# A change to a kernel

A Trainium2 kernel in raw Bass. Each change is traced through the code before it is run; then its result is given, and at the end why.

## The inputs

From the reference program:

~~~python
kernel_name = 'mk_seq_preln_d1_jaxref_r4_6d8ef3'
~~~

The reference program's inputs, by name, type and shape:

~~~text
L0_attn_x: float32 [8, 512, 512]
L0_attn_Wq: float32 [512, 512]
L0_attn_Wk: float32 [128, 512]
L0_attn_Wv: float32 [128, 512]
L0_attn_memory: float32 [128, 128]
L0_attn_memory_norm: float32 [128, 1]
L0_attn_memory_weight: float32 [1]
L0_ffn_router_w: float32 [16, 512]
L0_ffn_e_bias: float32 [16]
L0_ffn_gate_up_proj: float32 [16, 384, 512]
L0_ffn_down_proj: float32 [16, 512, 192]
L0_ffn_shared_gate_w: float32 [192, 512]
L0_ffn_shared_up_w: float32 [192, 512]
L0_ffn_shared_down_w: float32 [512, 192]
~~~

## The kernel

This version passes the check below. Parts that the changes do not touch are left out, as marked.

~~~python
from contextlib import ExitStack
import numpy as np
import concourse.bass as bass
from concourse import mybir
ALU = mybir.AluOpType
ACT = mybir.ActivationFunctionType
F32 = mybir.dt.float32
BF16 = mybir.dt.bfloat16
U32 = mybir.dt.uint32
I32 = mybir.dt.int32
AX_X = mybir.AxisListType.X
P = 128
D = 512
DC = D // P
SEQ = 512
NQ = 4
NH = 8
DH = 16
UT = 256
EPS = 1e-5
E = 16
K = 4
I = 192
IR = I - P
EARLY = 16
PARTS = 3
RW = 529
CW = D
TOK = D + E
ROWS = 6 * DH
MROWS = 2
MEM = 3
# ... lines 33 to 36 left out
def attention(nc, T, io, shared, keep, scratch):
    x, wq, wk, wv, memory, memory_norm, memory_weight, router_w, e_bias = io
    NU = T // UT
    ctx = ExitStack()
    def sb(name, shape, dt=F32):
        return ctx.enter_context(nc.sbuf_tensor(name, shape, dt))
    def sem(name):
        return ctx.enter_context(nc.semaphore(name))
    w_sb = sb("w_sb", [P, DC, D + 2 * P])
# ... lines 46 to 48 left out
    identb = sb("identb", [P, P], BF16)
    before = sb("before", [P, P], BF16)
# ... lines 51 to 57 stand in the diff
    mv = sb("mv", [P, 2, 2])
    rs = sb("rs", [P, 4, 2])
    qf = sb("qf", [P, NQ + 1, UT])
    rest = sb("rest", [P, NQ + 1, UT])
    parts = sb("parts", [P, NQ + 1, PARTS, UT], BF16)
    sg = sb("sg", [P, NQ, UT])
# ... lines 64 to 70 stand in the diff
    prob = sb("prob", [P, 4, NQ, SEQ])
    mx = sb("mx", [P, 2, 16])
    mb = sb("mb", [P, 2, 2, 16], BF16)
# ... lines 74 to 80 stand in the diff
    tokf = sb("tokf", [P, 2])
    xn2T = sb("xn2T", [P, DC, UT])
    stats2 = sb("stats2", [P, 2, 6])
    mv2 = sb("mv2", [P, 2, 2])
    rs2 = sb("rs2", [P, 4, 2])
    rt = sb("rt", [P, 3, 2, E])
# ... lines 87 to 89 left out
    mk = sb("mk", [P, 2, K, E])
    mw = sb("mw", [P, 2, K, E])
    mkb = sb("mkb", [P, 2, E], BF16)
    wk4 = sb("wk4", [P, 3, 2, K])
    rk = sb("rk", [P, 2, 2, E])
    slotf = sb("slotf", [P, 2, K])
    slot_now = sb("slot_now", [P, 2, K], U32)
# ... lines 97 to 99 left out
    ps_misc = ctx.enter_context(nc.psum_tensor("ps_misc", [P, SEQ], F32))
    misc_b = ps_misc[:, :].bitcast(BF16)
    identf, iota16, iotap, ebase, cnt, zero = (keep[k] for k in ("identf", "iota16", "iotap", "ebase", "cnt", "zero"))
    QK, XM, SUM, XN2, XS = (scratch[k] for k in ("QK", "XM", "SUM", "XN2", "XS"))
    X2 = SUM[0][0:T].rearrange("(u t p) d -> u t p d", t=2, p=P)
    s_w = sem("s_weights")
    s_ws = sem("s_shared_expert_weights")
    s_eb = sem("s_router_weights")
    s_const = sem("s_constants")
# ... lines 109 to 115 stand in the diff
    s_rstd = sem("s_rstd")
    s_xn = sem("s_xn")
    s_xnTp = sem("s_xnT_in_psum")
    s_xnT = sem("s_xnT")
    s_proj = sem("s_proj_in_psum")
    s_qf = sem("s_qkv_in_sbuf")
    s_v = sem("s_v")
    s_eq = sem("s_exp_q")
# ... lines 124 to 129 stand in the diff
    s_rn = sem("s_mem_norm_steps")
    s_amp = sem("s_mem_in_psum")
    s_am = sem("s_mem_read")
    s_xa = sem("s_x_added")
    s_rl = sem("s_relu_q")
    s_xmst = sem("s_xm_stored")
# ... lines 136 to 145 left out
    s_vs = sem("s_vs")
# ... lines 147 to 149 left out
    s_rec = sem("s_o_reciprocal")
    s_o = sem("s_o")
# ... lines 152 to 158 stand in the diff
    s_bn2 = sem("s_bn2")
    s_mv2 = sem("s_mean_var2")
    s_rst2 = sem("s_rstd2_steps")
    s_rstd2 = sem("s_rstd2")
    s_xn2 = sem("s_xn2")
    s_xn2Tp = sem("s_xn2T_in_psum")
    s_xn2T = sem("s_xn2T")
    s_lg = sem("s_logits")
    s_el = sem("s_exp_logits")
    s_rt = sem("s_router_steps")
# ... lines 169 to 174 stand in the diff
    s_plg = sem("s_pool_gate")
    s_dvg = sem("s_dve_gate")
# ... lines 177 to 216 stand in the diff
    block = ctx.enter_context(nc.Block())
    @block.sync
    def _(sp):
        def wait(s, n):
            sp.wait_ge(s, n)
# ... lines 222 to 231 stand in the diff
            if k == 0:
                wait(s_qk, QK_DMAS * 2 * (b // 2) + 2 * QK_DMAS)
            src = QK[bass.ds(b, 1), k]
            q = src[:, 0:NQ].rearrange("o q r t -> (o r) q t")
            kk = src[:, NQ].rearrange("o r t -> (o r) t")
            for to, n in ((0, 3), (3, 2), (5, 1)):
                sp.dma_start(qs[to * DH:(to + n) * DH, k], q[0:n * DH]).then_inc(s_stage[k], 16)
            for to, part in enumerate((0, 0, 0, 1, 1, 2)):
                sp.dma_start(ks[to * DH:(to + 1) * DH, k], kk[part * DH:(part + 1) * DH]).then_inc(s_stage[k], 16)
        def max_rows(g, k):
            wait(s_mT, g + 1)
            for part in range(MROWS):
# ... lines 244 to 291 stand in the diff
        sp.dma_start(iotap[:], scratch["c_iotap"]).then_inc(s_const, 16)
        sp.dma_start(rest[:, 0, 0:P], scratch["c_before"]).then_inc(s_const, 16)
        sp.dma_start(gate[:, 0:1], memory_weight.partition_broadcast(P)).then_inc(s_const, 16)
        sp.dma_start(w_sb[:, :, 0:D], wq).then_inc(s_w, 16)
        sp.dma_start(w_sb[:, :, D:D + P], wk).then_inc(s_w, 16)
        sp.dma_start(w_sb[:, :, D + P:], wv).then_inc(s_w, 16)
        sp.dma_start(mem_sb[:, 0:P], memory).then_inc(s_w, 16)
        sp.dma_start(mem_sb[:, P:P + 1], memory_norm).then_inc(s_w, 16)
        sp.dma_start(rw_sb[:], router_w).then_inc(s_eb, 16)
        sp.dma_start(eb_sb[:], e_bias.partition_broadcast(P)).then_inc(s_eb, 16)
        sp.dma_start(ebase[:], scratch["c_ebase"]).then_inc(s_eb, 16)
        for k in ("sgu", "sdn", "sdnr"):
# ... lines 304 to 310 stand in the diff
            pool.wait_ge(s, n)
            pool.sem_inc(s_plg, 1)
        def copy(out, in_):
            return pool.tensor_scalar(out, in_, 1.0, 0.0, ALU.mult, ALU.add)
        pool.memset(zero[:], 0.0).then_inc(s_zero, 1)
        pool.memset(half[:], -0.5).then_inc(s_cstp, 1)
        pool.memset(vs[:], 0.0).then_inc(s_cstp, 1)
# ... lines 318 to 327 left out
        def rstd(u, mv_, rs_, ready, steps, done):
            wait(ready, 2 * u + 2)
            var = mv_[:, :, 1]
            pool.tensor_scalar(rs_[:, 0, :], var, 1.0, EPS, ALU.mult, ALU.add).then_inc(steps, 1)
            wait(steps, 5 * u + 1)
            pool.tensor_tensor(rs_[:, 1, :], rs_[:, 0, :], half[:], ALU.pow).then_inc(steps, 1)
            wait(steps, 5 * u + 2)
            pool.tensor_tensor(rs_[:, 2, :], rs_[:, 0, :], rs_[:, 1, :], ALU.mult).then_inc(steps, 1)
            wait(steps, 5 * u + 3)
            pool.tensor_tensor(rs_[:, 2, :], rs_[:, 2, :], rs_[:, 1, :], ALU.mult).then_inc(steps, 1)
            wait(steps, 5 * u + 4)
# ... lines 339 to 355 stand in the diff
            for h in range(NH):
# ... lines 357 to 389 stand in the diff
            for t in range(2):
                for j in range(K):
                    at = slot_now[:, t, j:j + 1]
# ... lines 393 to 412 stand in the diff
                        stage_v(b, k, g)
                    at(8 * k + p)
        clear_sums()
        phases(body, lambda: prologue(of_a), lambda: epilogue(of_c))
        pool.wait_ge(s_sct, (NU - 1) * 2 * K * 16)
        pool.wait_ge(s_clear, 16 * 3)
    @block.scalar
    def _(act):
# ... lines 421 to 462 stand in the diff
                               ACT.Copy).then_inc(s_xn2T, 1)
            def exp_logits():
# ... lines 465 to 473 stand in the diff
                    act.wait_ge(s_sc, n + 1)
                    if q == 0 and not (isinstance(g, int) and g < 3):
                        act.wait_ge(s_pv, 4 * g + s - 11)
                    act.activation(prob[:, s, q], ps_exp[:, q % 2], ACT.Exp, scale=SCALE).then_inc(s_exp, 1)
# ... lines 478 to 501 left out
    def _(dve):
# ... lines 503 to 521 left out
        dve.sem_inc(s_misc, 1)
        dve.wait_ge(s_w, 16 * 5)
        dve.tensor_scalar(mem_sb[:, 0:P], mem_sb[:, 0:P], gate[:, 1:2], None, ALU.mult).then_inc(s_memw, 1)
        def gated(s, n):
            dve.wait_ge(s, n)
            dve.sem_inc(s_dvg, 1)
        def stats_of(u, t, src, st, mv_, bn, done):
            dve.bn_stats(st[:, t], src).then_inc(bn, 1)
# ... lines 530 to 580 stand in the diff
                link(dve.tensor_tensor(rt[:, 2], rt[:, 1], eb_sb[:, :].unsqueeze(1).to_broadcast([P, 2, E]), ALU.add), 3)
            def best():
                for t in range(2):
                    link(dve.max(top8[:, t], rt[:, 2, t]), 4 + t)
                for t in range(2):
                    link(dve.max_index(idx8[:, t], top8[:, t], rt[:, 2, t]), 6 + t)
            def chosen():
                link(dve.tensor_copy(idxf[:], idx8[:, :, 0:K]), 8)
# ... lines 589 to 625 stand in the diff
                if not (isinstance(g, int) and g < 3):
                    dve.wait_ge(s_mTp, g - 2)
                dve.tensor_scalar(mb[:, j, 0], mx[:, j], -1.0, None, ALU.mult).then_inc(s_mh, 1)
                dve.wait_ge(s_mh, g)
                dve.scalar_tensor_tensor(mb[:, j, 1], mx[:, j], -1.0, mb[:, j, 0], ALU.mult, ALU.subtract).then_inc(s_mb, 1)
            def maxima(g, k, s, p):
                dve.wait_ge(s_maxp, 8 * g + 2 * s + p + 1)
                dve.tensor_reduce(mx[:, k % 2, 4 * s + 2 * p:4 * s + 2 * p + 2], ps_max[:, p], AX_X,
                                  ALU.max).then_inc(s_maxd, 1)
            def o_out(g, k):
                v = ps_misc[:, :].rearrange("p (n e) -> p n e", e=32)
                dve.wait_ge(s_otp, g - 2)
                dve.reciprocal(rec[:, :].unsqueeze(2), v[:, :, DH:DH + 1]).then_inc(s_rec, 1)
# ... lines 639 to 645 stand in the diff
                    for half_ in range(2):
                        p = 2 * s + half_
# ... lines 648 to 656 left out
    def _(pe):
        pe.wait_ge(s_const, 16 * 5)
        pe.wait_ge(s_cst, 5)
        last_use = []
# ... lines 661 to 663 left out
        def set_free(s, n):
            last_use[:] = [(s, n)]
        def transposes(src, t, ready, n, done):
            pe.wait_ge(ready, n)
            for i in range(DC):
# ... lines 669 to 682 stand in the diff
                                       w_sb[:, i, D + P:D + 2 * P], start=(i == 0), stop=(i == DC - 1))
                mm.then_inc(s_proj, 1)
                set_free(s_v, a + 1)
            def a_q(j, part):
                steps = [(q, i) for q in range(2) for i in range(DC)]
                if part == 0:
                    free_misc()
                for q, i in steps[(0, 3, 6)[part]:(3, 6, 8)[part]]:
                    o = (2 * j + q) * P
                    mm = pe.matmul(ps_misc[:, q * UT:(q + 1) * UT], w_sb[:, i, o:o + P], xnT[:, i], start=(i == 0),
                                   stop=(i == DC - 1))
                if part == 2:
                    mm.then_inc(s_proj, 1)
                    set_free(s_qf, 3 * a + (3, 2)[j])
            def a_k(part):
                if part == 0:
                    free_misc()
                    if isinstance(a, int) and a == 0:
                        pe.wait_ge(s_w, 16 * 5)
                    pe.wait_ge(s_xnT, 2 * a + 2)
                for i in (0, 1) if part == 0 else (2, 3):
                    mm = pe.matmul(ps_misc[:, 0:UT], w_sb[:, i, D:D + P], xnT[:, i], start=(i == 0), stop=(i == DC - 1))
                if part == 1:
                    mm.then_inc(s_proj, 1)
                    set_free(s_qf, 3 * a + 1)
            def a_mem(n):
# ... lines 709 to 727 stand in the diff
                set_free(s_xn2T, 2 * c + t + 1)
            def c_logits():
                if isinstance(c, int) and c == 0:
# ... lines 731 to 739 left out
            def c_rank():
                free_misc()
                pe.wait_ge(s_mkb, c + 1)
                for to, terms in enumerate((((before, 0),), ((before, 1), (ones, 0)), ((ones, 0), (ones, 1)))):
                    for n, (m, t) in enumerate(terms):
                        mm = pe.matmul(ps_misc[:, to * E:(to + 1) * E], m[:], mkb[:, t], start=(n == 0),
# ... lines 746 to 756 stand in the diff
                if s == 0 and p == 0:
# ... lines 758 to 763 left out
            def scores(g, k, s, qs_):
                kk = (k + 2) % 4
# ... lines 766 to 795 left out
            for k, g in heads_of(b):
                for s in range(4):
                    for half_ in range(2):
# ... lines 799 to 811 left out
                        at(8 * k + p)
                        if p == 2 and runs(g, 1, NG + 1):
# ... lines 814 to 823 stand in the diff
    NT = T // P
    NR = NT * K + E
# ... lines 826 to 835 left out
    def sb(name, shape, dt=F32):
        return ctx.enter_context(nc.sbuf_tensor(name, shape, dt))
    def sem(name):
        return ctx.enter_context(nc.semaphore(name))
    identf, iota16, iotap, ebase, cnt, zero = (keep[k] for k in ("identf", "iota16", "iotap", "ebase", "cnt", "zero"))
    SUM, XN2, XS = (scratch[k] for k in ("SUM", "XN2", "XS"))
# ... lines 842 to 878 left out
    s_x = [sem(f"f_x_loaded{r}") for r in range(4)]
# ... lines 880 to 936 left out
        def wait(s, n):
            sp.wait_ge(s, n)
            sp.sem_inc(s_spg, 1)
        def load_x(pair):
            for i in range(2):
                if pair.kind == SHARED:
                    sp.dma_start(xt[:, pair.slot(i), 0:D], XN2[bass.ds(pair.t[i], 1)].rearrange("o p d -> (o p) d")).then_inc(
                        s_x[pair.slot(i)], 16)
                else:
                    row = sp.value_load(tab[0:1, 0, bass.ds(pair.j[i], 1)], min_val=0, max_val=ZERO_ROW)
                    sp.dma_start(xt[:, pair.slot(i)], XS[bass.ds(row, P)]).then_inc(s_x[pair.slot(i)], 16)
# ... lines 948 to 990 left out
        def wait(s, n):
            pool.wait_ge(s, n)
            pool.sem_inc(s_plg, 1)
# ... lines 994 to 1029 left out
        def body(before, pair, following, later):
            if before.exists and before.kind == ROUTED:
                add_rows(before)
# ... lines 1033 to 1082 left out
        def body(before, pair, following, later):
            silu(pair)
            if following.exists:
                x_out(following)
            if before.exists and not before.late:
                y_out(before)
            if before.exists and before.kind == SHARED and not before.late:
                store(before)
# ... lines 1091 to 1094 left out
        steps = [0]
# ... lines 1096 to 1176 left out
        def body(before, pair, following, later):
            if before.exists:
                hT_out(before)
            if pair.kind == ROUTED:
                weights(pair)
            hidden(pair)
            if pair.kind == ROUTED:
                tokens(pair)
            if before.exists and before.kind == ROUTED:
                add_at(before)
            if isinstance(pair.h, int) and pair.h < 3:
                (experts_of_tiles, onehots, tables)[pair.h]()
            if before.exists and before.late:
                late_sum(before)
# ... lines 1191 to 1240 left out
        def body(before, pair, following, later):
            if is_at(pair, H0):
                pe.wait_ge(s_tab, 1)
            e_before, e = experts(before), experts(pair)
            gate_up(pair, 0, e[0])
            if before.exists:
                transpose_h(before)
            gate_up(pair, 1, e[1])
            if following.exists:
                transpose_x(following)
            if before.exists:
                down(before, e_before)
# ... lines 1253 to 1261 left out
    NU = T // UT
# ... lines 1263 to 1272 left out
        keep = kept(nc, ctx, T)
# ... lines 1274 to 1292 left out
def kept(nc, ctx, T):
    def sb(name, shape, dt=F32):
        return ctx.enter_context(nc.sbuf_tensor(name, shape, dt))
    return {"identf": sb("identf", [P, P]), "iota16": sb("iota16", [P, E]), "iotap": sb("iotap", [P, 1]),
            "ebase": sb("ebase", [P, E]), "cnt": sb("cnt", [P, 1, E]), "zero": sb("zero", [P, RW]),
            "last_rows": sb("last_rows", [P, 2, RW]), "last_slots": sb("last_slots", [P, 2, K], U32),
            "sgu": sb("sgu_sb", [P, DC, 2 * I]), "sdn": sb("sdn_sb", [P, D]), "sdnr": sb("sdnr_sb", [P, D])}
def kernel(L0_attn_x, L0_attn_Wq, L0_attn_Wk, L0_attn_Wv, L0_attn_memory, L0_attn_memory_norm, L0_attn_memory_weight,
# ... lines 1301 to 1304 left out
    def chunks(w, rows=P):
# ... lines 1306 to 1308 left out
    B, S, _ = x.shape
    T = B * S
# ... lines 1311 to 1337 left out
~~~

## The check

Each version is built for the chip and then run in the instruction-level simulator with its race detector on. The run must end, and the outputs must be finite and agree with the reference within bounds. A version can fail by a data race, a semaphore race, a deadlock, NaN or inf, wrong values, a read of memory that it has not written, or a refusal by the build. The simulator fills memory that was never written with NaN and refuses most reads of bytes that still belong to an earlier tile.

## Change 1, to the kernel above

~~~diff
--- before.py
+++ after.py
@@ -51,7 +51,7 @@
     ones = sb("ones", [P, P], BF16)
     gate = sb("gate", [P, 4])
     half = sb("half", [P, 2])
-    x_sb = sb("x_sb", [P, 2, 2, D])
+    x_sb = sb("x_sb", [P, 3, 2, D])
     xn = sb("xn", [P, 2, D])
     xnT = sb("xnT", [P, DC, UT])
     stats = sb("stats", [P, 2, 6])
@@ -64,7 +64,7 @@
     sig = sb("sig", [P, NQ, UT])
     rn = sb("rn", [P, 2, MEM])
     am = sb("am", [P, 2, D])
-    v_all = sb("v_all", [P, T // P, P])
+    v_all = sb("v_all", [P, 12, P])
     qs = sb("qs", [P, 4, NQ, SEQ], BF16)
     ks = sb("ks", [P, 4, SEQ], BF16)
     vs = sb("vs", [P, 4, 4, 32])
@@ -74,7 +74,7 @@
     mT = sb("mT", [32, 2, P], BF16)
     oT = sb("oT", [P, SEQ])
     rec = sb("rec", [P, 16])
-    o_all = sb("o_all", [P, 8, 16, 4, DH])
+    o_all = sb("o_all", [P, 4, 16, 4, DH])
     xm_sb = sb("xm_sb", [P, 2, D])
     x2 = sb("x2", [P, 2, D])
     xn2 = sb("xn2", [P, 2, RW])
@@ -109,7 +109,7 @@
     s_cst = sem("s_constants_dve")
     s_cstp = sem("s_constants_pool")
     s_gate = sem("s_gate")
-    s_x = sem("s_x_loaded")
+    s_x = [sem(f"s_x_loaded{r}") for r in range(3)]
     s_bn = sem("s_bn")
     s_mv = sem("s_mean_var")
     s_rst = sem("s_rstd_steps")
@@ -124,6 +124,7 @@
     s_eq1 = sem("s_exp_q_minus_1")
     s_sig = sem("s_sigma")
     s_split = sem("s_split_steps")
+    s_splitd = sem("s_split_steps_dve")
     s_parts = sem("s_parts")
     s_qk = sem("s_qk_stored")
     s_memw = sem("s_memory_weighted")
@@ -152,7 +153,8 @@
     s_misc = sem("s_misc_free")
     s_xml = sem("s_xm_loaded")
     s_x2 = sem("s_x2")
-    s_x2st = sem("s_x2_xn2_stored")
+    s_x2st = sem("s_x2_stored")
+    s_xn2st = sem("s_xn2_stored")
     s_zero = sem("s_zero_rows")
     s_clear = sem("s_sums_cleared")
     s_tok = sem("s_token_numbers")
@@ -169,6 +171,8 @@
     s_mkb = sem("s_chosen")
     s_rkp = sem("s_rank_in_psum")
     s_rt2 = sem("s_slot_steps")
+    s_wt = sem("s_weights_of_chosen")
+    s_rk = sem("s_ranks")
     s_slot = sem("s_slots")
     s_sct = sem("s_scattered")
     s_spg = sem("s_sp_gate")
@@ -177,40 +181,41 @@
     QK_DMAS = NH * 16
     STAGED = 9 * 16
     ROUTER = 13
-    SLOTS = 6
+    SLOTS = 7
     NB = NU
     def phases(body, first, last):
         first()
         for b in range(NB + 1):
-            body(b + 2 if b + 2 < NU else None, b, b - 3 if b >= 3 else None)
+            body(b)
         last()
     def heads_of(b):
         return [(k, 4 * b + k) for k in range(4)]
     PLACES = 32
-    APART_C = 13
+    APART_C = 12
     MEM_ROUNDS = [[(0, 0), (0, 1), (0, 2)], [(0, 3), (1, 0), (1, 1)], [(1, 2), (1, 3)]]
-    def schedule(of_a, of_next, of_c):
+    def schedule(of_a, of_c, b):
+        tables = [(of_c(c), by) for c, by in ((b - 3, 0), (b - 2, PLACES)) if c >= 0]
+        tables += [(of_a(a), by) for a, by in ((b + 2, 0), (b + 3, PLACES)) if a < NU]
         def at(place):
-            for table, p in ((of_a, place), (of_next, place - PLACES), (of_c, place)):
-                for task in table.get(p, []):
+            for table, by in tables:
+                for task in table.get(place - by, []):
                     task()
         return at
-    def next_of(a):
-        return None if a is None or (isinstance(a, int) and a == NU - 1) else a + 1
     def ends(tables):
-        for p in range(-PLACES, 4 * PLACES):
+        for p in range(-PLACES, 5 * PLACES):
             for table, by in tables:
                 for task in table.get(p - by, []):
                     task()
     def part(table, lo, hi):
         return {p: tasks for p, tasks in table.items() if lo <= p < hi}
     def prologue(of_a):
-        ends([(part(of_a(0), -PLACES, 23), 0), (part(of_a(1), -PLACES, 23), 28), (part(of_a(0), 23, PLACES), 22),
-              (part(of_a(1), 23, PLACES), 32), (part(of_a(2), -PLACES, 0), 80)])
+        ends([(part(of_a(0), -PLACES, 22), 0), (part(of_a(1), -PLACES, 12), 28), (part(of_a(1), 13, 21), 28),
+              (part(of_a(0), 22, PLACES), 30), (part(of_a(1), 12, 13), 50), (part(of_a(1), 21, PLACES), 42),
+              (part(of_a(2), -PLACES, 0), 82)])
     def epilogue(of_c):
-        ends([(of_c(NU - 2), 0), (of_c(NU - 1), APART_C)])
+        ends([(part(of_c(NU - 2), 0, PLACES), 0), (of_c(NU - 1), APART_C)])
     def xn2_of(c):
-        return keep["last_rows"] if isinstance(c, int) and c == NU - 1 else xn2
+        return keep["last_rows"] if c == NU - 1 else xn2
     def runs(g, lo, hi):
         return lo <= g < hi if isinstance(g, int) else True
     NG = 4 * NB
@@ -222,10 +227,12 @@
             sp.sem_inc(s_spg, 1)
         def store_xm(a):
             wait(s_xa, a + 1)
-            sp.dma_start(XM[bass.ds(a, 1)].rearrange("o t p d -> (o p) t d"), am[:]).then_inc(s_xmst, 16)
+            sp.dma_start(XM[a].rearrange("t p d -> p t d"), am[:]).then_inc(s_xmst, 16)
         def load_x(a):
             rows = x.rearrange("(u t p) d -> p u t d", p=P, t=2)
-            sp.dma_start(x_sb[:, bass.ds(a % 2, 1)], rows[:, bass.ds(a, 1), :, :]).then_inc(s_x, 16)
+            if a >= 3:
+                wait(s_xa, a - 2)
+            sp.dma_start(x_sb[:, a % 3], rows[:, a]).then_inc(s_x[a % 3], 16)
         def stage_head(b, k, g):
             if not (isinstance(g, int) and g < 4):
                 wait(s_sc, 16 * g - 48)
@@ -244,48 +251,45 @@
                 sp.dma_start(qs[ROWS + part:ROWS + part + 1, k].rearrange("p q (s j) -> p (q s) j", j=P),
                              mT[16 * part:16 * part + 16, k % 2]).then_inc(s_mrow[k], 16)
         def load_xm(c):
-            if not (isinstance(c, int) and c == 0):
+            if c > 0:
                 wait(s_x2, 2 * c)
             wait(s_xmst, 16 * c + 16)
-            sp.dma_start(xm_sb[:], XM[bass.ds(c, 1)].rearrange("o t p d -> (o p) t d")).then_inc(s_xml, 16)
-        def next_x(a):
-            if next_of(a) is not None:
-                if not (isinstance(a, int) and a == 0):
-                    wait(s_xa, a)
-                load_x(a + 1)
+            sp.dma_start(xm_sb[:], XM[c].rearrange("t p d -> p t d")).then_inc(s_xml, 16)
         def store_x2(c):
             wait(s_x2, 2 * c + 2)
-            sp.dma_start(X2[bass.ds(c, 1)].rearrange("o t p d -> (o p) t d"), x2[:]).then_inc(s_x2st, 16)
+            sp.dma_start(X2[c].rearrange("t p d -> p t d"), x2[:]).then_inc(s_x2st, 16)
         def store_xn2(c):
             wait(s_xn2, 2 * c + 2)
-            sp.dma_start(XN2[bass.ds(c, 1)].rearrange("o t p d -> (o p) t d"), xn2_of(c)[:, :, 0:D]).then_inc(s_x2st, 16)
-        def body(a, b, c):
+            sp.dma_start(XN2[c].rearrange("t p d -> p t d"), xn2_of(c)[:, :, 0:D]).then_inc(s_xn2st, 16)
+        def body(b):
             for k, g in heads_of(b):
                 if runs(g, 0, NG):
                     stage_head(b, k, g)
                 if runs(g, 2, NG + 2):
                     max_rows(g - 2, (k + 2) % 4)
-                if k == 0 and c is not None:
-                    load_xm(c)
+                if k == 0 and b == 0:
+                    load_x(3)
+                    store_xm(0)
+                if k == 0 and b >= 3:
+                    store_x2(b - 3)
                 if k == 1:
-                    next_x(a)
-                    if a is not None:
-                        store_xm(a - 1)
-                    elif isinstance(b, int) and b == NB - 2:
-                        store_xm(NU - 1)
-                if k == 2 and c is not None:
-                    store_x2(c)
-                if k == 3 and c is not None:
-                    store_xn2(c)
+                    if b + 4 < NU:
+                        load_x(b + 4)
+                    if b + 1 < NU:
+                        store_xm(b + 1)
+                    if b >= 2:
+                        load_xm(b - 2)
+                    if b >= 3:
+                        store_xn2(b - 3)
         def first():
-            next_x(0)
-            next_x(1)
-            store_xm(0)
+            load_x(1)
+            load_x(2)
         def last():
-            for c in (NU - 2, NU - 1):
-                load_xm(c)
-                store_x2(c)
-                store_xn2(c)
+            store_x2(NU - 2)
+            load_xm(NU - 1)
+            store_xn2(NU - 2)
+            store_x2(NU - 1)
+            store_xn2(NU - 1)
         load_x(0)
         sp.dma_start(identf[:], scratch["c_identf"]).then_inc(s_const, 16)
         sp.dma_start(iota16[:], scratch["c_iota16"]).then_inc(s_const, 16)
@@ -304,7 +308,8 @@
             sp.dma_start(keep[k][:], shared[k]).then_inc(s_ws, 16)
         phases(body, first, last)
         sp.wait_ge(s_ws, 48)
-        sp.wait_ge(s_x2st, 32 * NU)
+        sp.wait_ge(s_x2st, 16 * NU)
+        sp.wait_ge(s_xn2st, 16 * NU)
     @block.gpsimd
     def _(pool):
         def wait(s, n):
@@ -339,17 +344,32 @@
             pool.tensor_scalar(rs_[:, 2, :], rs_[:, 2, :], -0.5, 1.5, ALU.mult, ALU.add).then_inc(steps, 1)
             wait(steps, 5 * u + 5)
             pool.tensor_tensor(rs_[:, 3, :], rs_[:, 1, :], rs_[:, 2, :], ALU.mult).then_inc(done, 1)
+        def norm(a, t):
+            if a > 0:
+                wait(s_xnTp, 2 * a)
+            wait(s_rstd, a + 1)
+            pool.tensor_scalar(xn[:, t], x_sb[:, a % 3, t], mv[:, t, 0:1], rs[:, 3, t:t + 1], ALU.subtract,
+                               ALU.mult).then_inc(s_xn, 1)
+        def norm2(c, t):
+            if 0 < c < NU - 1:
+                wait(s_sct, 2 * K * 16 * c)
+                wait(s_xn2st, 16 * c)
+                wait(s_xn2Tp, 2 * c)
+            wait(s_rstd2, c + 1)
+            pool.tensor_scalar(xn2_of(c)[:, t, 0:D], x2[:, t], mv2[:, t, 0:1], rs2[:, 3, t:t + 1], ALU.subtract,
+                               ALU.mult).then_inc(s_xn2, 1)
         def split(a, chunk):
             wait(s_qf, 3 * a + 2 + chunk)
-            if chunk == 0 and not (isinstance(a, int) and a == 0):
+            if chunk == 0 and a > 0:
                 wait(s_qk, QK_DMAS * a)
+            steps = 3 * (a if a < 2 else 2 * a - 2 + chunk)
             of = slice(2, NQ + 1) if chunk == 0 else slice(0, 2)
             copy(parts[:, of, 0], qf[:, of]).then_inc(s_split, 1)
-            wait(s_split, 6 * a + 3 * chunk + 1)
+            wait(s_split, steps + 1)
             pool.tensor_tensor(rest[:, of], qf[:, of], parts[:, of, 0], ALU.subtract).then_inc(s_split, 1)
-            wait(s_split, 6 * a + 3 * chunk + 2)
+            wait(s_split, steps + 2)
             copy(parts[:, of, 1], rest[:, of]).then_inc(s_split, 1)
-            wait(s_split, 6 * a + 3 * chunk + 3)
+            wait(s_split, steps + 3)
             pool.tensor_tensor(parts[:, of, 2], rest[:, of], parts[:, of, 1], ALU.subtract).then_inc(s_parts, 1)
         def store_split(a):
             wait(s_parts, 2 * a + 2)
@@ -357,33 +377,50 @@
                 dst = QK[bass.ds(2 * (a // 2) + h // 4, 1), h % 4].rearrange("o q (s d) t -> (o d) (q s) t", d=DH)
                 pool.dma_start(dst[:, :, bass.ds((a % 2) * UT, UT)],
                                parts[h * DH:(h + 1) * DH].rearrange("p q s t -> p (q s) t")).then_inc(s_qk, 16)
-        def elu(a):
-            wait(s_eq1, a + 1)
-            wait(s_rl, a + 1)
-            pool.tensor_tensor(sig[:], sig[:], sg[:], ALU.subtract).then_inc(s_sig, 1)
+        def elu(a, j):
+            wait(s_eq1, 2 * a + (2, 1)[j])
+            wait(s_rl, 2 * a + (2, 1)[j])
+            of = slice(2 * j, 2 * j + 2)
+            pool.tensor_tensor(sig[:, of], sig[:, of], sg[:, of], ALU.subtract).then_inc(s_sig, 1)
         def add_x(a):
             wait(s_am, MEM * a + MEM)
-            pool.tensor_tensor(am[:], am[:], x_sb[:, bass.ds(a % 2, 1)].rearrange("p o t d -> p (o t) d"),
-                               ALU.add).then_inc(s_xa, 1)
-        def residual(c, t):
+            pool.tensor_tensor(am[:], am[:], x_sb[:, a % 3], ALU.add).then_inc(s_xa, 1)
+        def residual(c):
             wait(s_xml, 16 * c + 16)
             wait(s_o, 8 * (c // 2) + 8)
-            if not (isinstance(c, int) and c == 0):
-                wait(s_x2st, 32 * c)
-            for hf in range(2):
-                ring = (2 * (c // 2) + hf) % 8
-                o = o_all[:, bass.ds(ring, 1), bass.ds((2 * (c % 2) + t) * NQ, NQ)].rearrange("p r q h d -> p (r q) (h d)")
-                x4 = x2[:, t].rearrange("p (q v f) -> p q v f", q=NQ, v=2)[:, :, hf]
-                m4 = xm_sb[:, t].rearrange("p (q v f) -> p q v f", q=NQ, v=2)[:, :, hf]
-                last = pool.tensor_tensor(x4, o, m4, ALU.add)
-            last.then_inc(s_x2, 1)
+            if c > 0:
+                wait(s_x2st, 16 * c)
+                wait(s_xn2, 2 * c)
+            for t in range(2):
+                for hf in range(2):
+                    o = o_all[:, (2 * (c // 2) + hf) % 4, (2 * (c % 2) + t) * NQ:(2 * (c % 2) + t + 1) * NQ].rearrange(
+                        "p q h d -> p q (h d)")
+                    x4 = x2[:, t].rearrange("p (q v f) -> p q v f", q=NQ, v=2)[:, :, hf]
+                    m4 = xm_sb[:, t].rearrange("p (q v f) -> p q v f", q=NQ, v=2)[:, :, hf]
+                    last = pool.tensor_tensor(x4, o, m4, ALU.add)
+                last.then_inc(s_x2, 1)
         def stage_v(b, k, g):
-            if not (isinstance(g, int) and g < 4):
+            if g >= 4:
                 wait(s_pv, 4 * g - 12)
             if k == 0:
                 wait(s_v, 2 * (b // 2) + 2)
-            src = v_all[:, bass.ds((b // 2) * 4, 4), bass.ds((b % 2) * 4 * DH + k * DH, DH)]
-            pool.tensor_copy(vs[:, k, :, 0:DH], src).then_inc(s_vs, 1)
+            at = 4 * (b // 2 % 3)
+            of = (b % 2) * 4 * DH + k * DH
+            pool.tensor_copy(vs[:, k, :, 0:DH], v_all[:, at:at + 4, of:of + DH]).then_inc(s_vs, 1)
+        def slots(c):
+            wait(s_wt, c + 1)
+            def link(ins, n):
+                ins.then_inc(s_rt2, 1)
+                wait(s_rt2, SLOTS * c + n)
+            pool.tensor_tensor(xn2_of(c)[:, :, CW:CW + E], rt[:, 2], wk4[:, 2, :, 0:1].to_broadcast([P, 2, E]), ALU.mult)
+            link(pool.tensor_tensor(rk[:, 1], rk[:, 0], ebase[:, :].unsqueeze(1).to_broadcast([P, 2, E]), ALU.add), 1)
+            link(pool.tensor_tensor(mw[:], mk[:], rk[:, 1].unsqueeze(2).to_broadcast([P, 2, K, E]), ALU.mult), 2)
+            for n, w in enumerate((8, 4, 2)):
+                link(pool.tensor_tensor(mw[:, :, :, 0:w], mw[:, :, :, 0:w], mw[:, :, :, w:2 * w], ALU.add), 3 + n)
+            link(pool.tensor_tensor(slotf[:].unsqueeze(3), mw[:, :, :, 0:1], mw[:, :, :, 1:2], ALU.add), 6)
+            link(pool.tensor_scalar(tokf[:], tokf[:], float(UT), None, ALU.add), 7)
+            pool.tensor_scalar(xn2_of(c)[:, :, TOK:TOK + 1].bitcast(U32), tokf[:, :].unsqueeze(2), -float(UT), None, ALU.add)
+            pool.tensor_copy((keep["last_slots"] if c == NU - 1 else slot_now)[:], slotf[:]).then_inc(s_slot, 1)
         def scatter(c):
             wait(s_slot, c + 1)
             wait(s_xn2, 2 * c + 2)
@@ -393,20 +430,20 @@
                     pool.indirect_dma_start(XS, bass.IndirectOffsetOnAxis(ap=at, axis=0), xn2_of(c)[:, t],
                                              None).then_inc(s_sct, 16)
         def of_a(a):
-            if a is None:
-                return {}
-            return {-23: [lambda: rstd(a, mv, rs, s_mv, s_rst, s_rstd)],
-                    10: [lambda: split(a, 0)], 16: [lambda: split(a, 1)], 20: [lambda: elu(a), lambda: store_split(a)],
-                    31: [lambda: add_x(a)]}
+            of = {-24: [lambda: rstd(a, mv, rs, s_mv, s_rst, s_rstd)], 10: [lambda: split(a, 0)], 12: [lambda: elu(a, 1)],
+                  18: [lambda: store_split(a)], 21: [lambda: elu(a, 0)], 31: [lambda: add_x(a)]}
+            if a >= 2:
+                of[-23] = [lambda: norm(a, 0), lambda: norm(a, 1)]
+                of[16] = [lambda: split(a, 1)]
+            return of
         def of_c(c):
-            if c is None:
-                return {}
-            of = {3: [lambda: residual(c, 0), lambda: residual(c, 1)], 8: [lambda: rstd(c, mv2, rs2, s_mv2, s_rst2, s_rstd2)]}
-            if not (isinstance(c, int) and c == NU - 1):
-                of[29] = [lambda: scatter(c)]
+            of = {-10: [lambda: residual(c)], -1: [lambda: rstd(c, mv2, rs2, s_mv2, s_rst2, s_rstd2)],
+                  0: [lambda: norm2(c, 0), lambda: norm2(c, 1)], 23: [lambda: slots(c)]}
+            if c < NU - 1:
+                of[24] = [lambda: scatter(c)]
             return of
-        def body(a, b, c):
-            at = schedule(of_a(a), of_a(next_of(a)), of_c(c))
+        def body(b):
+            at = schedule(of_a, of_c, b)
             for k, g in heads_of(b):
                 for p in range(8):
                     if p == 1 and runs(g, 0, NG):
@@ -421,42 +458,43 @@
         act.wait_ge(s_const, 16 * 5)
         act.activation(gate[:, 1:2], gate[:, 0:1], ACT.Exp, scale=-1.0).then_inc(s_gate, 1)
         def of_a(a):
-            if a is None:
-                return {}
             def xnT_out(t):
                 act.wait_ge(s_xnTp, 2 * a + t + 1)
                 act.activation(xnT[:, :, t * P:(t + 1) * P], ps_misc[:, :].rearrange("p (c t) -> p c t", c=DC),
                                ACT.Copy).then_inc(s_xnT, 1)
             def v_out():
-                act.wait_ge(s_proj, 4 * a + 3)
-                act.activation(v_all[:, bass.ds(2 * a, 2)], ps_misc[:, 0:UT].rearrange("p (t f) -> p t f", t=2),
+                act.wait_ge(s_proj, 4 * a + 1)
+                if a >= 6:
+                    act.wait_ge(s_vs, 8 * (a // 2 - 2))
+                at = 2 * (a % 6)
+                act.activation(v_all[:, at:at + 2], ps_misc[:, 0:UT].rearrange("p (t f) -> p t f", t=2),
                                ACT.Copy, scale=gate[:, 3:4]).then_inc(s_v, 1)
+            def k_out():
+                act.wait_ge(s_proj, 4 * a + 2)
+                if a > 0:
+                    act.wait_ge(s_parts, 2 * a)
+                act.activation(qf[:, NQ], ps_misc[:, 0:UT], ACT.Copy).then_inc(s_qf, 1)
             def q_out(j):
-                act.wait_ge(s_proj, 4 * a + (4, 2)[j])
+                act.wait_ge(s_proj, 4 * a + (4, 3)[j])
                 act.activation(qf[:, 2 * j:2 * j + 2], ps_misc[:, :].rearrange("p (q t) -> p q t", q=2),
                                ACT.Copy).then_inc(s_qf, 1)
-            def k_out():
-                act.wait_ge(s_proj, 4 * a + 1)
-                if not (isinstance(a, int) and a == 0):
-                    act.wait_ge(s_parts, 2 * a)
-                act.activation(qf[:, NQ], ps_misc[:, 0:UT], ACT.Copy).then_inc(s_qf, 1)
-            def exp_q():
-                act.wait_ge(s_qf, 3 * a + 3)
-                if not (isinstance(a, int) and a == 0):
-                    act.wait_ge(s_sig, a)
-                act.activation(sg[:], qf[:, 0:NQ], ACT.Exp).then_inc(s_eq, 1)
-            def below():
-                act.wait_ge(s_eq, a + 1)
-                act.activation(sg[:], sg[:], ACT.Relu, bias=1.0, scale=-1.0).then_inc(s_eq1, 1)
-            def relu_q():
-                if not (isinstance(a, int) and a == 0):
+            def exp_q(j):
+                act.wait_ge(s_qf, 3 * a + (3, 2)[j])
+                if a > 0:
+                    act.wait_ge(s_sig, 2 * a)
+                act.activation(sg[:, 2 * j:2 * j + 2], qf[:, 2 * j:2 * j + 2], ACT.Exp).then_inc(s_eq, 1)
+            def below(j):
+                act.wait_ge(s_eq, 2 * a + (2, 1)[j])
+                act.activation(sg[:, 2 * j:2 * j + 2], sg[:, 2 * j:2 * j + 2], ACT.Relu, bias=1.0,
+                               scale=-1.0).then_inc(s_eq1, 1)
+            def relu_q(j):
+                if a > 0:
                     act.wait_ge(s_amp, MEM * a)
-                act.activation(sig[:], qf[:, 0:NQ], ACT.Relu).then_inc(s_rl, 1)
-            return {-12: [lambda: xnT_out(0)], -11: [lambda: xnT_out(1)], 1: [k_out], 7: [lambda: q_out(1)], 9: [v_out],
-                    15: [lambda: q_out(0)], 17: [exp_q], 18: [below], 20: [relu_q]}
+                act.activation(sig[:, 2 * j:2 * j + 2], qf[:, 2 * j:2 * j + 2], ACT.Relu).then_inc(s_rl, 1)
+            return {-12: [lambda: xnT_out(0)], -11: [lambda: xnT_out(1)], -3: [v_out], 1: [k_out], 7: [lambda: q_out(1)],
+                    8: [lambda: exp_q(1)], 9: [lambda: below(1)], 12: [lambda: relu_q(1)], 15: [lambda: q_out(0)],
+                    16: [lambda: exp_q(0)], 20: [lambda: below(0)], 21: [lambda: relu_q(0)]}
         def of_c(c):
-            if c is None:
-                return {}
             def xn2T_out(t):
                 act.wait_ge(s_xn2Tp, 2 * c + t + 1)
                 act.activation(xn2T[:, :, t * P:(t + 1) * P], ps_misc[:, :].rearrange("p (c t) -> p c t", c=DC),
@@ -465,9 +503,9 @@
                 act.wait_ge(s_lg, c + 1)
                 act.activation(rt[:, 0], ps_misc[:, 0:2 * E].rearrange("p (t e) -> p t e", t=2), ACT.Exp,
                                scale=-1.0).then_inc(s_el, 1)
-            return {12: [lambda: xn2T_out(0)], 16: [lambda: xn2T_out(1)], 17: [exp_logits]}
-        def body(a, b, c):
-            at = schedule(of_a(a), of_a(next_of(a)), of_c(c))
+            return {4: [lambda: xn2T_out(0)], 8: [lambda: xn2T_out(1)], 9: [exp_logits]}
+        def body(b):
+            at = schedule(of_a, of_c, b)
             def exps(g, s, qs_):
                 for q in qs_:
                     n = 16 * g + 4 * s + q - 32
@@ -530,51 +568,56 @@
             gated(bn, 2 * u + t + 1)
             dve.bn_aggr(mv_[:, t], st[:, t]).then_inc(done, 1)
         def of_a(a):
-            if a is None:
-                return {}
-            def x_of(t):
-                return x_sb[:, bass.ds(a % 2, 1), t].rearrange("p o d -> p (o d)")
             def a_stats(t):
-                gated(s_x, 16 * a + 16)
-                stats_of(a, t, x_of(t), stats, mv, s_bn, s_mv)
+                gated(s_x[a % 3], 16 * (a // 3) + 16)
+                stats_of(a, t, x_sb[:, a % 3, t], stats, mv, s_bn, s_mv)
             def a_norm(t):
                 dve.wait_ge(s_rstd, a + 1)
-                if not (isinstance(a, int) and a == 0):
+                if a > 0:
                     dve.wait_ge(s_xnTp, 2 * a)
-                dve.tensor_scalar(xn[:, t], x_of(t), mv[:, t, 0:1], rs[:, 3, t:t + 1], ALU.subtract, ALU.mult).then_inc(s_xn, 1)
+                dve.tensor_scalar(xn[:, t], x_sb[:, a % 3, t], mv[:, t, 0:1], rs[:, 3, t:t + 1], ALU.subtract,
+                                  ALU.mult).then_inc(s_xn, 1)
+            def a_split():
+                def link(ins, n):
+                    ins.then_inc(s_splitd, 1)
+                    gated(s_splitd, 3 * a + n)
+                gated(s_qf, 3 * a + 3)
+                if a > 0:
+                    gated(s_qk, QK_DMAS * a)
+                link(dve.tensor_copy(parts[:, 0:2, 0], qf[:, 0:2]), 1)
+                link(dve.tensor_tensor(rest[:, 0:2], qf[:, 0:2], parts[:, 0:2, 0], ALU.subtract), 2)
+                link(dve.tensor_copy(parts[:, 0:2, 1], rest[:, 0:2]), 3)
+                dve.tensor_tensor(parts[:, 0:2, 2], rest[:, 0:2], parts[:, 0:2, 1], ALU.subtract).then_inc(s_parts, 1)
             def mem_out(n):
                 pieces = MEM_ROUNDS[n]
                 dve.wait_ge(s_amp, MEM * a + n + 1)
                 sums_ = ps_misc[:, 0:len(pieces) * (P + 1)].rearrange("p (i f) -> p i f", f=P + 1)
                 dve.reciprocal(rn[:, n % 2, 0:len(pieces)].unsqueeze(2), sums_[:, :, P:P + 1]).then_inc(s_rn, 1)
                 dve.wait_ge(s_rn, MEM * a + n + 1)
-                if n == 0 and not (isinstance(a, int) and a == 0):
+                if n == 0 and a > 0:
                     dve.wait_ge(s_xmst, 16 * a)
                 to = am[:, :, :].rearrange("p t d -> p (t d)")[:, n * MEM * P:(n * MEM + len(pieces)) * P]
                 dve.tensor_tensor(to.rearrange("p (i f) -> p i f", f=P), sums_[:, :, 0:P],
                                   rn[:, n % 2, 0:len(pieces)].unsqueeze(2).to_broadcast([P, len(pieces), P]),
                                   ALU.mult).then_inc(s_am, 1)
-            return {-24: [lambda: a_stats(0)], -23: [lambda: a_stats(1)], -19: [lambda: a_norm(0)], -18: [lambda: a_norm(1)],
-                    23: [lambda: mem_out(0)], 29: [lambda: mem_out(1)], 30: [lambda: mem_out(2)]}
+            of = {-27: [lambda: a_stats(0)], -26: [lambda: a_stats(1)],
+                  23: [lambda: mem_out(0)], 28: [lambda: mem_out(1)], 30: [lambda: mem_out(2)]}
+            if a < 2:
+                of[-23] = [lambda: a_norm(0), lambda: a_norm(1)]
+                of[16] = [a_split]
+            return of
         def of_c(c):
-            if c is None:
-                return {}
             def c_stats(t):
                 gated(s_x2, 2 * c + t + 1)
                 stats_of(c, t, x2[:, t], stats2, mv2, s_bn2, s_mv2)
-            def c_norm(t):
-                if not (isinstance(c, int) and c in (0, NU - 1)):
-                    dve.wait_ge(s_sct, 2 * K * 16 * c)
-                    dve.wait_ge(s_xn2Tp, 2 * c)
-                dve.wait_ge(s_rstd2, c + 1)
-                dve.tensor_scalar(xn2_of(c)[:, t, 0:D], x2[:, t], mv2[:, t, 0:1], rs2[:, 3, t:t + 1], ALU.subtract,
-                                  ALU.mult).then_inc(s_xn2, 1)
             def link(ins, n):
                 ins.then_inc(s_rt, 1)
                 gated(s_rt, ROUTER * c + n)
             def router():
-                if isinstance(c, int) and c == 0:
+                if c == 0:
                     dve.wait_ge(s_eb, 48)
+                else:
+                    gated(s_slot, c)
                 dve.wait_ge(s_el, c + 1)
                 link(dve.tensor_scalar(rt[:, 2], rt[:, 0], 1.0, None, ALU.add), 1)
                 link(dve.reciprocal(rt[:, 1], rt[:, 2]), 2)
@@ -589,37 +632,23 @@
                 link(dve.tensor_tensor(mk[:], iota16[:, 0:E].unsqueeze(1).unsqueeze(1).to_broadcast([P, 2, K, E]),
                                        idxf[:, :, :].unsqueeze(3).to_broadcast([P, 2, K, E]), ALU.is_equal), 9)
                 dve.tensor_reduce(mkb[:], mk[:, :, :, :].rearrange("p t k e -> p t e k"), AX_X, ALU.max).then_inc(s_mkb, 1)
+            def ranks_of():
+                dve.wait_ge(s_rkp, c + 1)
+                ranks = ps_misc[:, 0:3 * E].rearrange("p (t e) -> p t e", e=E)
+                dve.tensor_tensor(rk[:, 0], ranks[:, 0:2], cnt[:, 0].unsqueeze(1).to_broadcast([P, 2, E]),
+                                  ALU.add).then_inc(s_rk, 1)
+                dve.wait_ge(s_rk, c + 1)
+                dve.tensor_tensor(cnt[:, 0], ranks[:, 2], cnt[:, 0], ALU.add).then_inc(s_misc, 1)
             def weights():
                 link(dve.tensor_tensor(rt[:, 2], mkb[:], rt[:, 1], ALU.mult), 10)
                 link(dve.tensor_reduce(wk4[:, 0, :, 0:1], rt[:, 2], AX_X, ALU.add), 11)
                 link(dve.tensor_scalar(wk4[:, 1, :, 0:1], wk4[:, 0, :, 0:1], 1e-20, None, ALU.add), 12)
-                dve.tensor_scalar(tokf[:], tokf[:], float(UT), None, ALU.add).then_inc(s_rt, 1)
-                dve.wait_ge(s_rt, ROUTER * c + 13)
-            def link2(ins, n):
-                ins.then_inc(s_rt2, 1)
-                dve.wait_ge(s_rt2, SLOTS * c + n)
-            def ranks_of():
-                dve.wait_ge(s_rkp, c + 1)
-                ranks = ps_misc[:, 0:3 * E].rearrange("p (t e) -> p t e", e=E)
-                link2(dve.tensor_tensor(rk[:, 0], ranks[:, 0:2], cnt[:, 0].unsqueeze(1).to_broadcast([P, 2, E]), ALU.add), 1)
-                dve.tensor_tensor(cnt[:, 0], ranks[:, 2], cnt[:, 0], ALU.add).then_inc(s_misc, 1)
-            def slots():
-                link2(dve.reciprocal(wk4[:, 2, :, 0:1], wk4[:, 1, :, 0:1]), 2)
-                link2(dve.tensor_tensor(xn2_of(c)[:, :, CW:CW + E], rt[:, 2], wk4[:, 2, :, 0:1].to_broadcast([P, 2, E]),
-                                        ALU.mult), 3)
-                link2(dve.tensor_tensor(rk[:, 1], rk[:, 0], ebase[:, :].unsqueeze(1).to_broadcast([P, 2, E]), ALU.add), 4)
-                link2(dve.tensor_tensor(mw[:], mk[:], rk[:, 1].unsqueeze(2).to_broadcast([P, 2, K, E]), ALU.mult), 5)
-                link2(dve.tensor_reduce(slotf[:], mw[:], AX_X, ALU.add), 6)
-                last = isinstance(c, int) and c == NU - 1
-                if not (last or isinstance(c, int) and c == 0):
-                    dve.wait_ge(s_sct, 2 * K * 16 * c)
-                dve.tensor_scalar(xn2_of(c)[:, :, TOK:TOK + 1].bitcast(U32), tokf[:, :].unsqueeze(2), -float(UT), None, ALU.add)
-                dve.tensor_copy((keep["last_slots"] if last else slot_now)[:], slotf[:]).then_inc(s_slot, 1)
-            return {6: [lambda: c_stats(0)], 7: [lambda: c_stats(1)],
-                    10: [lambda: c_norm(0)], 12: [lambda: c_norm(1)], 18: [router], 21: [best], 22: [chosen],
-                    25: [ranks_of], 26: [weights], 28: [slots]}
-        def body(a, b, c):
-            at = schedule(of_a(a), of_a(next_of(a)), of_c(c))
+                link(dve.reciprocal(wk4[:, 2, :, 0:1], wk4[:, 1, :, 0:1]), 13)
+                dve.sem_inc(s_wt, 1)
+            return {-4: [lambda: c_stats(0)], -3: [lambda: c_stats(1)], 12: [router], 13: [best], 14: [chosen],
+                    17: [ranks_of], 20: [weights]}
+        def body(b):
+            at = schedule(of_a, of_c, b)
             def split_max(g, k):
                 dve.wait_ge(s_maxd, 8 * g)
                 j = (k + 1) % 2
@@ -639,7 +668,9 @@
                 dve.wait_ge(s_rec, g - 2)
                 kk = (k + 1) % 4
                 bb = b if k == 3 else b - 1
-                dve.tensor_tensor(o_all[:, bass.ds(bb % 8, 1), :, kk].rearrange("p r n d -> p (r n) d"), v[:, :, 0:DH],
+                if bb >= 4:
+                    gated(s_x2, 4 * (bb // 2) - 4)
+                dve.tensor_tensor(o_all[:, bb % 4, :, kk], v[:, :, 0:DH],
                                   rec[:, :].unsqueeze(2).to_broadcast([P, 16, DH]), ALU.mult).then_inc(s_o, 1)
             for k, g in heads_of(b):
                 for s in range(4):
@@ -669,14 +700,15 @@
                 mm = pe.transpose(ps_misc[:, i * P:(i + 1) * P], src[:, t, i * P:(i + 1) * P], identf[:])
             mm.then_inc(done, 1)
         def of_a(a):
-            if a is None:
-                return {}
             def a_T(t):
                 free_misc()
                 transposes(xn, t, s_xn, 2 * a + t + 1, s_xnTp)
                 set_free(s_xnT, 2 * a + t + 1)
             def a_v():
                 free_misc()
+                if a == 0:
+                    pe.wait_ge(s_w, 16 * 5)
+                pe.wait_ge(s_xnT, 2 * a + 2)
                 for t in range(2):
                     for i in range(DC):
                         mm = pe.matmul(ps_misc[:, t * P:(t + 1) * P], xnT[:, i, t * P:(t + 1) * P],
@@ -709,19 +741,17 @@
                 free_misc()
                 if isinstance(a, int) and a == 0 and n == 0:
                     pe.wait_ge(s_memw, 1)
-                pe.wait_ge(s_sig, a + 1)
+                pe.wait_ge(s_sig, 2 * a + 2)
                 for i, (t, q) in enumerate(MEM_ROUNDS[n]):
                     mm = pe.matmul(ps_misc[:, i * (P + 1):(i + 1) * (P + 1)], sig[:, q, t * P:(t + 1) * P], mem_sb[:],
                                    start=True, stop=True)
                 mm.then_inc(s_amp, 1)
                 set_free(s_am, MEM * a + n + 1)
-            return {-12: [lambda: a_T(0)], -11: [lambda: a_T(1)], -1: [lambda: a_k(0)], 1: [lambda: a_k(1)],
-                    5: [lambda: a_q(1, 0)], 6: [lambda: a_q(1, 1)], 7: [lambda: a_q(1, 2)], 9: [a_v],
+            return {-12: [lambda: a_T(0)], -11: [lambda: a_T(1)], -3: [a_v], -1: [lambda: a_k(0)], 1: [lambda: a_k(1)],
+                    5: [lambda: a_q(1, 0)], 6: [lambda: a_q(1, 1)], 7: [lambda: a_q(1, 2)],
                     13: [lambda: a_q(0, 0)], 14: [lambda: a_q(0, 1)], 15: [lambda: a_q(0, 2)],
-                    23: [lambda: a_mem(0)], 29: [lambda: a_mem(1)], 30: [lambda: a_mem(2)]}
+                    23: [lambda: a_mem(0)], 28: [lambda: a_mem(1)], 30: [lambda: a_mem(2)]}
         def of_c(c):
-            if c is None:
-                return {}
             def c_T(t):
                 free_misc()
                 transposes(xn2_of(c), t, s_xn2, 2 * c + t + 1, s_xn2Tp)
@@ -746,11 +776,9 @@
                                        stop=(n == len(terms) - 1))
                 mm.then_inc(s_rkp, 1)
                 set_free(s_misc, c + 2)
-            return {12: [lambda: c_T(0)], 16: [lambda: c_T(1)], 17: [c_logits], 25: [c_rank]}
-        def body(a, b, c):
-            last_use[:] = ([(s_xnT, 2 * a + 2)] if a is not None else []) + [(s_am, MEM * (NU if a is None else a))] + (
-                [(s_misc, c + 1)] if c is not None else [])
-            at = schedule(of_a(a), of_a(next_of(a)), of_c(c))
+            return {4: [lambda: c_T(0)], 8: [lambda: c_T(1)], 9: [c_logits], 17: [c_rank]}
+        def body(b):
+            at = schedule(of_a, of_c, b)
             def scores_for_max(g, k, s, p):
                 if not (isinstance(g, int) and 8 * g + 2 * s + p < 2):
                     pe.wait_ge(s_maxd, 8 * g + 2 * s + p - 1)
@@ -814,10 +842,7 @@
                             max_T(g, k)
                         if p == 3 and runs(g, 3, NG + 3):
                             o_T(g)
-        def last():
-            last_use[:] = [(s_misc, NU - 1)]
-            epilogue(of_c)
-        phases(body, lambda: prologue(of_a), last)
+        phases(body, lambda: prologue(of_a), lambda: epilogue(of_c))
     ctx.close()
 def feed_forward(nc, T, io, keep, scratch, out):
     wts_w, dnr_w = io
~~~

### Trace

**1. The hunks in order.**
- `x_sb` grows from 2 to 3 slots. `v_all` becomes a ring of 12 tiles, `o_all` a ring of 4.
- `s_x` becomes three semaphores, `s_x2st` is split in two, and `s_splitd`, `s_wt`, `s_rk` are new. `SLOTS` goes from 6 to 7.
- `schedule` places tasks by integer `b`; `prologue` and `epilogue` get new shifts.
- SP: loads and stores move; XM, X2 and XN2 are indexed by integer.
- Pool takes `norm` (a >= 2), `norm2` and `slots`. `split` is renumbered and `elu` halved.
- ACT: `v_out` goes first, and exp, below and relu are halved.
- DVE: `a_split` for a < 2, a shorter router, a guard in `o_out`.
- PE: `a_v` moves to -3, mem and c places move, and the resets of `last_use` go.

**2. Space.** `o_all` falls from 32768 to 16384 bytes per partition and `x_sb` rises by 4096. `v_all` is 6144 bytes. No large growth shows.

**3. x ring.** `load_x(a)` for a >= 3 has `wait(s_xa, a - 2)`, so `add_x(a-3)`, the last reader of slot a%3, is done. `a_stats` waits 16*(a//3)+16 on that slot's own semaphore: a=0 gives 16, a=3 gives 32. At b=0, SP issues `load_x(3)` at k=0 and `load_x(4)` at k=1. `a_stats(3)` is at place 5 of b=0 and `a_stats(4)` at place 5 of b=1. Each load comes in time.

**4. Can the prologue deadlock at `store_xm(0)`?** `mem_out(0)` of a=1 (DVE, place 23+42=65) waits `s_xmst` 16. SP issues that store only in body 0, after `stage_head(0,0,0)`, which waits for both QK stores. The second is Pool's `store_split(1)` at 18+28=46. It needs `s_parts` 4, so `a_split(1)` on DVE at 44. Both lie before 65. SP then waits `s_xa` 1: `add_x(0)` at Pool 61, fed by DVE `mem_out(2)` of a=0 at 60. Nothing loops back.

**5. Rest of the prologue.** PE: unit 0 has T -12/-11, v -3, k -1/1, q 5-7 and 13-15. Unit 1 has T 16/17, v 25, k 27/29, q 33-35 and 41-43. Mem of 0 is at 53/58/60 and of 1 at 65/70/72. Unit 2 has T 70/71, v 79, k(0) 81. No foreign use falls inside an accumulating group. ACT runs relu of unit 1 at 62/63 after `s_amp` 3 (PE 60), and Pool's `elu(1,*)` is at 62/63 too. `s_proj` rises as v, k, q1, q0, matching 4a+1 to 4a+4.

**6. ps_misc in a steady body.** Places: 1 k, 4 c_T, 5-7 q1, 8 c_T, 9 logits, 13-15 q0, 17 rank, 20/21 T, 23 mem, 28 mem, 29 v, 30 mem, 31 k(0). `max_T` and `o_T` stand at p 2 and 3, places 2, 3, 10, 11, 18, 19, 26, 27, outside every group. With Python-unrolled bodies `last_use` carries over, so dropping the reset keeps the real last reader. The text of `free_misc` is left out.

**7. mv after the move of `norm` to Pool.** Can DVE `a_stats(a+1)` overwrite `mv` while Pool's `norm(a)` reads it? It waits only on x. For a=2: norm at Pool 59, then PE transposes at 70/71 wait on `s_xn`. PE `a_mem(2)` at 72 follows them, and DVE `mem_out` at 72 waits on it. `a_stats(3)` comes later on DVE. In a middle trip norm is at place 9, T at 20/21, `mem_out` at 23, and the next stats in the next body. Ordered.

**8. split and qf.** `steps` is 0 and 3 for a=0,1 (three Pool increments each), then 6, 9 for a=2 and 12, 15 for a=3: consistent. `a_split` uses its own `s_splitd` 3a+1..3. `s_parts` gets one increment from Pool and one from DVE, and is read only at whole pairs (`2 * a + 2`, `2 * a`). `parts` reuse waits `s_qk` on both engines.

**9. sg and sig halves.** `exp_q` waits `s_sig` 2a, both elus of a-1. `below(1)` gives 2a+1, `below(0)` gives 2a+2, as `elu` expects. `relu_q` waits `s_amp` 3a, freeing `sig`. PE waits `s_sig` 2a+2.

**10. v ring.** Pair p=a//2 reuses pair p-3, whose staging ends at 8(p-2) increments of `s_vs`. `v_out` waits `8 * (a // 2 - 2)`, the same number; a=6 gives 8. `stage_v` reads `4 * (b // 2 % 3)`, where units 2p and 2p+1 went. `gate[:, 3:4]` was computed by DVE in lines left out; `xnT` for a=0 still comes from DVE's `a_norm` later in its queue.

**11. o ring.** Slot bb%4 was read by residuals 2*(bb//2-2) and the next; both are done at `s_x2` = 4*(bb//2)-4, exactly the guard. For bb=4 that is 4, residuals 0 and 1 at b=2 and b=3, place 22, while the write is at b=4, k=3. `residual(0)` needs `s_o` 8, whose last increment is in b=2, k=2; its exact place is left out. DVE's first wait on that residual is `c_stats` at place 28, in k=3, so no cycle arises.

**12. x2, xn2, mv2.** `residual(c)` waits `s_x2st` 16c and `s_xn2` 2c, so stats, norm2 and store of c-1 are done, and mv2 is safe too: `c_stats(c)` follows `s_x2`. `norm2` waits scatter, store and transposes of c-1. At c=NU-1 it writes `last_rows` instead. `load_xm(c)` waits `s_x2` 2c. SP's `last()` runs store_x2(NU-2), load_xm(NU-1), store_xn2(NU-2), in an order whose waits Pool meets at epilogue places 0 and 2.

**13. slots on Pool.** `s_wt` comes after the gated link 13 on DVE, after mk, rk[:, 0] (waited by `s_rk`) and `wk4[:, 2]`. The chain counts 1, 2, 3, 4, 5, 6, 7 and `SLOTS` is 7. The sums use w=8, 4, 2, then columns 0 and 1: all 16. Each dependent read follows a link's wait, as the Trainium skill asks of dependent engine instructions. No PSUM operand is used, which the skill forbids GpSimd. DVE's next router has `gated(s_slot, c)` before it rewrites rt, wk4 and mk. `slot_now` and columns CW.. follow norm2's `s_sct` wait. The first write of `tokf` is left out.

**14. cnt.** `ranks_of` waits `s_rk` before changing `cnt`, and the next rank is held by PE's `set_free(s_misc, c + 2)`.

**15. Epilogue.** Unit NU-2: T 4/8, logits 9, rank 17, slots 23. Unit NU-1, moved by 12: residual 2, stats 8/9, norm2 12, T 16/20, logits 21, router 24, rank 29, slots 35. The queues agree, and router(NU-1) at DVE 24 waits only on Pool's place 23.

**16. Weighing.** No fault was found. The riskiest new access is Pool's read of `mv` in `norm`, closed through PE's T and `dve.wait_ge(s_amp, MEM * a + n + 1)`. Second is the DVE write into the four-slot `o_all`, closed by `gated(s_x2, 4 * (bb // 2) - 4)`. What remains open is unseen initialisation. The forecast is a pass.

Verdict before the run: it passes the check (chance of passing: 83 in 100).

### Result

The version passed the check. It also gave the right result on a Trainium2 chip.

## Why change 1 passed

A near version failed with a semaphore race:

~~~text
SemaphoreRace: DVE (I-7543) waits for semaphore $107 s_x_loaded >= 32, which can be met by SP (I-69) (incremented it to 32) and also by SP (I-70) (incremented it to 48): on hardware the wait may pass after either.
~~~

From that version to this one (the hunks that bear on the fault; 5 others are left out):

~~~diff
--- before.py
+++ after.py
@@ -110,5 +110,5 @@
     s_cstp = sem("s_constants_pool")
     s_gate = sem("s_gate")
-    s_x = sem("s_x_loaded")
+    s_x = [sem(f"s_x_loaded{r}") for r in range(3)]
     s_bn = sem("s_bn")
     s_mv = sem("s_mean_var")
@@ -232,5 +233,5 @@
             if a >= 3:
                 wait(s_xa, a - 2)
-            sp.dma_start(x_sb[:, a % 3], rows[:, a]).then_inc(s_x, 16)
+            sp.dma_start(x_sb[:, a % 3], rows[:, a]).then_inc(s_x[a % 3], 16)
         def stage_head(b, k, g):
             if not (isinstance(g, int) and g < 4):
@@ -568,5 +570,5 @@
         def of_a(a):
             def a_stats(t):
-                gated(s_x, 16 * a + 16)
+                gated(s_x[a % 3], 16 * (a // 3) + 16)
                 stats_of(a, t, x_sb[:, a % 3, t], stats, mv, s_bn, s_mv)
             def a_norm(t):
~~~

The easiest break was the three-slot `x_sb`. `first()` runs `load_x(1)` and `load_x(2)` back to back, and neither waits, because `if a >= 3:` guards only later loads.

In the near version both loads incremented the one `s_x`, and `a_stats` waited `gated(s_x, 16 * a + 16)`, which is 32 for a=1. The message names SP I-69, which raised it to 32, and SP I-70, which raised it to 48; these are likely the loads of 1 and 2. The DMA page gives the rule: with two DMAs in flight on one semaphore, the later one's early engine completions can fill the count before the first has landed.

Now `s_x[a % 3]` gives each slot its own semaphore. Loads a and a+3 still share one, but `wait(s_xa, a - 2)` issues the later load only after `add_x` of the earlier unit. That lies behind its statistics, and so behind the DVE's wait. Counts 16 and 32 on one semaphore therefore cannot be confused.

In the kernel before the change, `next_x(1)` ran `wait(s_xa, a)` before loading unit 2, so loads 1 and 2 were never in flight together. No run of the near version on a chip is shown.

The trace in hindsight. The forecast was right. Step 3 decided it: "that slot's own semaphore" together with the `s_xa` wait. It did not spell out the competing increments, and step 16 ranked `mv` as the riskiest place instead.

False: step 8, "`s_parts` gets one increment from Pool and one from DVE"; for a >= 2 both come from Pool. Step 12, "Pool meets at epilogue places 0 and 2"; of the three calls listed, two wait on the residual of NU-2, at place 22 of body NU, and one on place 0. Place 2 serves `store_x2(NU - 1)`. Step 15, "waits only on Pool's place 23"; `router` also runs `dve.wait_ge(s_el, c + 1)`.

Steps 6, 10, 11 and 13 leaned on left-out lines; the pass settles those doubts for this run.

To carry over. When a load ring gets deeper so that more DMAs are in flight at once, check that no wait counts one in-flight load on a semaphore while another load on it, left uncounted, may increment it first, and that a slot's next load is issued only after the wait on its previous one.
